# Final-pair handling in the closing join: results loaded, weighed, summed and sent in two column halves, with the tail order of the sync, scalar and vector engines adjusted

A Trainium2 kernel in raw Bass, reviewed for correctness before it was run.

## The reference

~~~python
import numpy as np
import jax
import jax.numpy as jnp
def _softmax(x, axis=-1):
    return jax.nn.softmax(x, axis=axis)
def _gelu(x):
    return jax.nn.gelu(x, approximate=True)
def _silu(x):
    return jax.nn.silu(x)
def _sigmoid(x):
    return jax.nn.sigmoid(x)
def _layernorm(x, axis=-1, eps=1e-05):
    m = jnp.mean(x, axis=axis, keepdims=True)
    v = jnp.var(x, axis=axis, keepdims=True)
    return (x - m) / jnp.sqrt(v + eps)
def _scatter_add(tgt, idx, src, axis=0):
    return tgt.at[idx].add(src)
def _segment_sum(src, seg, n):
    return jax.ops.segment_sum(src, seg, n)
kernel_name = 'mk_metaformer_d1_conv_nchw512_r4_1ee51f'
def setup_inputs(seed: int=0):
    np.random.seed(seed)
    _w = jnp.asarray
    def _rec_inputs():
        import jax
        import jax.numpy as jnp
        _gk = jax.random.key(seed)
        x = -0.000125 + 0.9999 * jax.random.normal(jax.random.fold_in(_gk, 1), (16, 128, 16, 16), jnp.float32)
        return x
    x = _rec_inputs()
    def _L0_conv_setup():
        import jax, jax.numpy as jnp
        import numpy as np
        from jax import lax
        DIM = 128
        MED = 2 * DIM
        NF = 4
        SIZE = 16
        FS = SIZE // 2 + 1
        HR = int(0.5 * DIM)
        HS = int(0.5 * DIM)
        B = 16
        def _conv1x1(x, w, b):
            return jnp.einsum('bchw,oc->bohw', x, w[:, :, 0, 0]) + b[None, :, None, None]
        def _conv3x3(x, w, b):
            return lax.conv_general_dilated(x, w, (1, 1), 'SAME') + b[None, :, None, None]
        key = jax.random.key(seed)
        ks = jax.random.split(key, 12)
        n = lambda k, shape, s=0.02: jax.random.normal(k, shape, jnp.float32) * s
        return dict(x=jax.random.normal(ks[0], (B, DIM, SIZE, SIZE), jnp.float32), w_pw1=n(ks[1], (MED, DIM)), w_pw2=n(ks[2], (DIM, MED)), star_scale=jnp.ones((1,), jnp.float32), star_bias=jnp.zeros((1,), jnp.float32), rw_fc1_w=n(ks[3], (HR, DIM, 1, 1)), rw_fc1_b=jnp.zeros((HR,), jnp.float32), rw_conv_w=n(ks[4], (HR, HR, 1, 1)), rw_conv_b=jnp.zeros((HR,), jnp.float32), rw_fc2_w=n(ks[5], (NF * MED, HR, 1, 1)), rw_fc2_b=jnp.zeros((NF * MED,), jnp.float32), sp_fc1_w=n(ks[6], (HS, DIM, 3, 3)), sp_fc1_b=jnp.zeros((HS,), jnp.float32), sp_fc2_w=n(ks[7], (NF * MED, HS, 3, 3)), sp_fc2_b=jnp.zeros((NF * MED,), jnp.float32), complex_weights=n(ks[8], (SIZE, FS, NF, 2), 0.02), spatial_weights=n(ks[9], (SIZE, SIZE, NF), 0.03))
    _L0_conv_all = _L0_conv_setup()
    _L0_conv_in = {k: v for k, v in _L0_conv_all.items() if k in ('w_pw1', 'w_pw2', 'star_scale', 'star_bias', 'rw_fc1_w', 'rw_fc1_b', 'rw_conv_w', 'rw_conv_b', 'rw_fc2_w', 'rw_fc2_b', 'sp_fc1_w', 'sp_fc1_b', 'sp_fc2_w', 'sp_fc2_b', 'complex_weights', 'spatial_weights')}
    del _L0_conv_all
    def _L0_ffn_setup():
        import jax, jax.numpy as jnp
        import numpy as np
        NUM_EXPERTS = 8
        TOP_K = 2
        key = jax.random.key(seed)
        ks = jax.random.split(key, 5)
        B, T, D, H, E = (8, 1024, 128, 384, NUM_EXPERTS)
        scale = 0.02
        x = jax.random.normal(ks[0], (B, T, D), dtype=jnp.float32)
        gate_w = jax.random.normal(ks[1], (E, D), dtype=jnp.float32) * scale
        w1 = jax.random.normal(ks[2], (E, H, D), dtype=jnp.float32) * scale
        w3 = jax.random.normal(ks[3], (E, H, D), dtype=jnp.float32) * scale
        w2 = jax.random.normal(ks[4], (E, D, H), dtype=jnp.float32) * scale
        return {'x': x, 'gate_w': gate_w, 'w1': w1, 'w3': w3, 'w2': w2}
    _L0_ffn_all = _L0_ffn_setup()
    _L0_ffn_in = {k: v for k, v in _L0_ffn_all.items() if k in ('gate_w', 'w1', 'w3', 'w2')}
    del _L0_ffn_all
    return {'x': x, 'L0_conv_w_pw1': _L0_conv_in['w_pw1'], 'L0_conv_w_pw2': _L0_conv_in['w_pw2'], 'L0_conv_star_scale': _L0_conv_in['star_scale'], 'L0_conv_star_bias': _L0_conv_in['star_bias'], 'L0_conv_rw_fc1_w': _L0_conv_in['rw_fc1_w'], 'L0_conv_rw_fc1_b': _L0_conv_in['rw_fc1_b'], 'L0_conv_rw_conv_w': _L0_conv_in['rw_conv_w'], 'L0_conv_rw_conv_b': _L0_conv_in['rw_conv_b'], 'L0_conv_rw_fc2_w': _L0_conv_in['rw_fc2_w'], 'L0_conv_rw_fc2_b': _L0_conv_in['rw_fc2_b'], 'L0_conv_sp_fc1_w': _L0_conv_in['sp_fc1_w'], 'L0_conv_sp_fc1_b': _L0_conv_in['sp_fc1_b'], 'L0_conv_sp_fc2_w': _L0_conv_in['sp_fc2_w'], 'L0_conv_sp_fc2_b': _L0_conv_in['sp_fc2_b'], 'L0_conv_complex_weights': _L0_conv_in['complex_weights'], 'L0_conv_spatial_weights': _L0_conv_in['spatial_weights'], 'L0_ffn_gate_w': _L0_ffn_in['gate_w'], 'L0_ffn_w1': _L0_ffn_in['w1'], 'L0_ffn_w3': _L0_ffn_in['w3'], 'L0_ffn_w2': _L0_ffn_in['w2']}
def reference(x, L0_conv_w_pw1, L0_conv_w_pw2, L0_conv_star_scale, L0_conv_star_bias, L0_conv_rw_fc1_w, L0_conv_rw_fc1_b, L0_conv_rw_conv_w, L0_conv_rw_conv_b, L0_conv_rw_fc2_w, L0_conv_rw_fc2_b, L0_conv_sp_fc1_w, L0_conv_sp_fc1_b, L0_conv_sp_fc2_w, L0_conv_sp_fc2_b, L0_conv_complex_weights, L0_conv_spatial_weights, L0_ffn_gate_w, L0_ffn_w1, L0_ffn_w3, L0_ffn_w2):
    import jax
    import jax.numpy as jnp
    def _L0_conv_ref(x, w_pw1, w_pw2, star_scale, star_bias, rw_fc1_w, rw_fc1_b, rw_conv_w, rw_conv_b, rw_fc2_w, rw_fc2_b, sp_fc1_w, sp_fc1_b, sp_fc2_w, sp_fc2_b, complex_weights, spatial_weights):
        import jax, jax.numpy as jnp
        import numpy as np
        from jax import lax
        DIM = 128
        MED = 2 * DIM
        NF = 4
        SIZE = 16
        FS = SIZE // 2 + 1
        HR = int(0.5 * DIM)
        HS = int(0.5 * DIM)
        B = 16
        def _conv1x1(x, w, b):
            return jnp.einsum('bchw,oc->bohw', x, w[:, :, 0, 0]) + b[None, :, None, None]
        def _conv3x3(x, w, b):
            return lax.conv_general_dilated(x, w, (1, 1), 'SAME') + b[None, :, None, None]
        Bn, _, H, W = x.shape
        r = jax.nn.relu(_conv1x1(x, rw_fc1_w, rw_fc1_b))
        r = jax.nn.relu(_conv1x1(r, rw_conv_w, rw_conv_b))
        r = _conv1x1(r, rw_fc2_w, rw_fc2_b)
        routeing = jax.nn.softmax(r.mean(axis=(2, 3)).reshape(Bn, NF, MED), axis=1)
        s = jax.nn.relu(_conv3x3(x, sp_fc1_w, sp_fc1_b))
        s = _conv3x3(s, sp_fc2_w, sp_fc2_b)
        spatial_routeing = jax.nn.softmax(s.mean(axis=(2, 3)).reshape(Bn, NF, MED), axis=1)
        xc = jnp.transpose(x, (0, 2, 3, 1))
        xp = jnp.einsum('bhwc,mc->bhwm', xc, w_pw1)
        xp = star_scale * jnp.square(jax.nn.relu(xp)) + star_bias
        xf = jnp.fft.rfft2(xp, axes=(1, 2), norm='ortho')
        cw = lax.complex(complex_weights[..., 0], complex_weights[..., 1])
        weight = jnp.einsum('bfc,hwf->bhwc', routeing.astype(cw.dtype), cw)
        spatial_weight = jnp.einsum('bfc,hwf->bhwc', spatial_routeing, spatial_weights)
        xs = jnp.fft.irfft2(xf * weight, s=(H, W), axes=(1, 2), norm='ortho')
        out = xp * spatial_weight + xs
        out = jnp.einsum('bhwm,dm->bhwd', out, w_pw2)
        return jnp.transpose(out, (0, 3, 1, 2))
    def _L0_ffn_ref(x, gate_w, w1, w3, w2):
        import jax, jax.numpy as jnp
        import numpy as np
        NUM_EXPERTS = 8
        TOP_K = 2
        B, T, D = x.shape
        E = gate_w.shape[0]
        xf = x.reshape(-1, D)
        N = xf.shape[0]
        gate_logits = xf @ gate_w.T
        weights, indices = jax.lax.top_k(gate_logits, TOP_K)
        weights = jax.nn.softmax(weights, axis=-1)
        combine = jnp.zeros((N, E), dtype=xf.dtype).at[jnp.arange(N)[:, None], indices].add(weights)
        out = jnp.zeros_like(xf)
        for e in range(E):
            h = jax.nn.silu(xf @ w1[e].T) * (xf @ w3[e].T)
            y = h @ w2[e].T
            out = out + combine[:, e:e + 1] * y
        return out.reshape(B, T, D)
    def _gn(v, G=32, eps=1e-05):
        B_, C_, H_, W_ = v.shape
        g = v.reshape(B_, G, C_ // G, H_, W_)
        m = jnp.mean(g, axis=(2, 3, 4), keepdims=True)
        s = jnp.var(g, axis=(2, 3, 4), keepdims=True)
        return ((g - m) / jnp.sqrt(s + eps)).reshape(v.shape)
    def _ln_c(v, eps=1e-06):
        m = jnp.mean(v, axis=1, keepdims=True)
        s = jnp.var(v, axis=1, keepdims=True)
        return (v - m) / jnp.sqrt(s + eps)
    def _ln_t(v, eps=1e-05):
        m = jnp.mean(v, axis=-1, keepdims=True)
        s = jnp.var(v, axis=-1, keepdims=True)
        return (v - m) / jnp.sqrt(s + eps)
    def _to_tokens(v):
        B_, C_, H_, W_ = v.shape
        return v.reshape(B_, C_, H_ * W_).transpose(0, 2, 1)
    def _from_tokens(t, like):
        B_, C_, H_, W_ = like.shape
        return t.transpose(0, 2, 1).reshape(B_, C_, H_, W_)
    x = x + _L0_conv_ref(_ln_c(x), L0_conv_w_pw1, L0_conv_w_pw2, L0_conv_star_scale, L0_conv_star_bias, L0_conv_rw_fc1_w, L0_conv_rw_fc1_b, L0_conv_rw_conv_w, L0_conv_rw_conv_b, L0_conv_rw_fc2_w, L0_conv_rw_fc2_b, L0_conv_sp_fc1_w, L0_conv_sp_fc1_b, L0_conv_sp_fc2_w, L0_conv_sp_fc2_b, L0_conv_complex_weights, L0_conv_spatial_weights)
    t = _to_tokens(x)
    t = t + _L0_ffn_ref(_ln_t(t), L0_ffn_gate_w, L0_ffn_w1, L0_ffn_w3, L0_ffn_w2)
    x = _from_tokens(t, x)
    return x
_drawn_inputs = setup_inputs
def setup_inputs(seed=0):
    import zlib
    import numpy as np
    out = dict(_drawn_inputs(seed))
    spreads = {'L0_conv_rw_fc1_b': (0.0, 0.8),
     'L0_conv_rw_conv_b': (0.0, 0.8),
     'L0_conv_rw_fc2_b': (0.0, 0.8),
     'L0_conv_sp_fc1_b': (0.0, 0.8),
     'L0_conv_sp_fc2_b': (0.0, 0.8)}
    factors = {'L0_conv_w_pw1': 8.0,
     'L0_conv_w_pw2': 8.0,
     'L0_conv_rw_fc1_w': 8.0,
     'L0_conv_rw_conv_w': 8.0,
     'L0_conv_rw_fc2_w': 8.0,
     'L0_conv_sp_fc1_w': 8.0,
     'L0_conv_sp_fc2_w': 8.0,
     'L0_conv_complex_weights': 8.0,
     'L0_conv_spatial_weights': 8.0,
     'L0_ffn_gate_w': 8.0,
     'L0_ffn_w1': 7.902,
     'L0_ffn_w3': 7.841,
     'L0_ffn_w2': 7.846}
    for name, (base, spread) in spreads.items():
        noise = np.random.default_rng([zlib.crc32(name.encode()), seed]).standard_normal(out[name].shape)
        drawn = base * np.exp(spread * noise) if base else spread * noise
        out[name] = jnp.asarray(drawn.astype(out[name].dtype))
    for name, factor in factors.items():
        out[name] = (out[name] * factor).astype(out[name].dtype)
    return out
~~~

## The kernel before

This version passed the check below.

Parts that the change does not touch are left out, as marked.

~~~python
from contextlib import ExitStack
import numpy as np
import concourse.bass as bass
from concourse import mybir
ALU = mybir.AluOpType
ACT = mybir.ActivationFunctionType
AX = mybir.AxisListType
F32 = mybir.dt.float32
F32R = mybir.dt.float32r
I32 = mybir.dt.int32
U32 = mybir.dt.uint32
F16 = mybir.dt.float16
ds = bass.ds
P = 128
DIM = 128
MED = 2 * DIM
NF = 4
SIZE = 16
FS = SIZE // 2 + 1
PIX = SIZE * SIZE
BATCH = 16
PAIRS = BATCH // 2
HALF = 64
QUART = 32
TAPS = 9
PAD = SIZE + 2
NTOK = BATCH * PIX
TILES = NTOK // P
E = 8
HID = 384
HC = HID // P
BATCHES = PAIRS // 2
B_TILES = TILES // BATCHES
BUFS = 8
Y_BUFS = 24
ROW = DIM + 2
REGION = NTOK + P
ROWS = E * REGION + E * P
RUN_TILES = (2 * NTOK + E * (P - 1)) // P
STEPS = (RUN_TILES + 1) // 2
FIRST = (0, 8, 16, 24, 40, 72)
ROUNDS = len(FIRST) - 1
EARLY_TILES = 56
NOBODY = 1000.0
X_CHUNKS = (0, 1, 3, 5, PAIRS)
RS_PAIRS = 2
LATE = PAIRS - 2
HALF_STAR = PAIRS * 512
EARLY = 6
JOIN_STEP = 31
LN_C_EPS = 1e-6
LN_T_EPS = 1e-5
def fourier_tables():
# ... lines 54 to 60 left out
    for par in range(2):
# ... lines 62 to 65 left out
        assert 2 * len(full) + len(real) == P
        for n, (ky, kx) in enumerate(full):
            th = (2 * np.pi / SIZE) * (ky * h + kx * w)
            re, im = n, n + 64
# ... lines 70 to 77 left out
            for b, cr, ci in terms:
# ... lines 79 to 81 left out
                sel[1, 1, b, par, im] += ci
        for n, (ky, kx) in enumerate(real):
            row = (len(full) + n) if n < 2 else (64 + len(full) + n - 2)
            cs = np.cos((2 * np.pi / SIZE) * (ky * h + kx * w)).ravel()
# ... lines 86 to 118 left out
def deferred(i):
    return isinstance(i, int) and i >= PAIRS - 2
def flat(ap):
    return ap.rearrange("p a n -> p (a n)")
def metaformer(nc, io):
    with ExitStack() as ctx:
        def sb(name, shape, dt=F32):
            return ctx.enter_context(nc.sbuf_tensor(name, shape, dt))
        xs_dram = nc.dram_tensor("xs_dram", (ROWS, ROW), F32).ap()
        r_dram = nc.dram_tensor("r_dram", (2, 2, 2, NF, PAIRS * 4 * P), F32).ap()
        y_dram = nc.dram_tensor("y_dram", (2 * NTOK + 2 * E * P, DIM), F32).ap()
# ... lines 130 to 137 left out
        with nc.sbuf_tensor("wp1", [P, MED], F32) as wp1:
# ... lines 139 to 154 left out
        T = sb("T", [P, TILES, DIM])
        mix = sb("mix", [P, 2, TILES])
        idx_dispatch = sb("idx_dispatch", [P, BATCHES, 2, B_TILES], U32)
        idx_scatter = sb("idx_scatter", [P, FIRST[-1]], U32)
# ... lines 159 to 167 left out
        with nc.sbuf_tensor("images", [P, 4 * PAD * PAD + PAIRS * PIX + 1024], F32) as images:
# ... lines 169 to 175 left out
        XR = images[:, 0:TILES * ROW].rearrange("p (i q r) -> p i q r", q=4, r=ROW)
# ... lines 177 to 188 left out
        RS = sb("RS", [P, 2, 2, PAIRS, P], F32R)
        q_e32 = sb("q_e32", [P, 2 * E], I32)
        spec = sb("spec", [P, 2, PAIRS, 512])
        with nc.sbuf_tensor("shared", [P, 7680], F32) as shared:
# ... lines 193 to 198 left out
        with nc.sbuf_tensor("star", [P, 2, PAIRS, 512], F32) as star, nc.sbuf_tensor("buf", [P, 8, 512], F32) as buf:
# ... lines 200 to 230 left out
        q_jcmp = qa(32 * 2 * E)
        ql = area(flat(lg[:]), 0)
        q_expert = ql(FIRST[-1])
        q_row, q_digit = ql(32), ql(32)
# ... lines 235 to 252 left out
        xg = [xg_all[:, b, 0:DIM] for b in range(BUFS)]
        xgt = [[xgt_hl[:, u, h] for h in range(2)] for u in range(2)]
        silu = [ff(HID), ff(HID)]
        hid = [[ff(HID), ff(HID)] for _ in range(2)]
        hidt = [ff(2 * HID), hidt_far]
        w1_hl = (RS[:].rearrange("p c g b m -> p (c g b m)")[:, 0:E * HID], w_lo[:, 0:E * HID])
        w3_hl = (w3_hi[:, :], w_lo[:, HALF_STAR:HALF_STAR + E * HID])
        cc = area(star_area, 0)
        ci = area(images[:, :], 0)
        cr = [area(t[:], 0) for t in (rw2, turned_b)]
        y_homes = [(ci(512), ci(512)) for _ in range(4)] + [(take(512), take(512)) for take in cr]
        y_homes += [(cc(512), cc(512)) for _ in range(PAIRS - EARLY)]
        ya, yb = ([home[k] for home in y_homes] for k in range(2))
        psum = ctx.enter_context(nc.psum_tensor("psum", [P, 8, 512], F32))
        bank = [psum[:, n, :] for n in range(8)]
        ps_tr, ps_r, ps_pw, ps_x, ps_conv = bank[0], bank[1], bank[2:4], bank[4:6], bank[6:8]
        ps_w, ps_v, ps_y = bank[0:3], (bank[3:5], bank[5:7]), bank[7]
        ps_logit = bank[6]
        ps_rank = bank[7]
        p_x, p_y, p_h1, p_h3, p_ht = bank[0], bank[1], bank[2:4], bank[4:6], psum[:, 6:8, 0:HID]
        p_turned, p_logit, p_rank = bank[0][:, 2 * P:4 * P], bank[1][:, 2 * P:2 * P + 2 * E], bank[1][:, 3 * P:4 * P]
        S = {n: ctx.enter_context(nc.semaphore(n)) for n in (
            "ident_in consts_in tab_in x_in0 x_in1 x_in2 x_in3 route_in w1_in w3_in w2_in w_hi w_lo pad_zero coef_zero mhalf_set coef_ps "
            "coef_hi coef_lo coef_in a_stats a_aggr a_eps a_rstd a_norm a_tr a_xl wp_in wp_hi wp_lo a_xc a_xp a_pw a_conv a_rw1 a_relu_s "
            "a_relu_r a_rw2 a_rsum a_rows a_relu a_sq a_star a_fold a_dft a_spec r_cols r_full r_taps r_mm "
            "r_log r_max r_sub r_exp r_sum r_rec r_norm r_hi r_lo r_out0 r_out1 r_rows0 r_rows1 b_w b_sw b_p b_cross b_u b_ud b_y "
            "b_vt b_vts b_w2 b_t b_stats b_aggr b_eps b_rstd b_shift b_norm b_turned0 b_turned1 b_tr b_tnt "
            "b_gate b_logit q_iota q_token q_tri q_dve q_ready q_exp_done q_count q_rank q_mixed q_place "
            "q_tables d_out0 d_out1 d_out2 d_out3 d_out4 pad_far pad_in f_pe f_act f_dve f_h f_silu f_hid f_ht "
            "rs_zero k_zero w_zero r_cat c_weighed c_weighed_b c_sum c_done out_sent").split()}
        S.update({f"{n}{b}": ctx.enter_context(nc.semaphore(f"{n}{b}")) for n, count in (("g_x", BUFS), ("y_out", Y_BUFS // 2))
                  for b in range(count)})
        S.update({f"c_in{i}": ctx.enter_context(nc.semaphore(f"c_in{i}")) for i in range(PAIRS)})
        def star_at(j, i):
            return flat(star[:, j, ds(i, 1), :])
        def spec_at(lo, hi, e, i):
            return flat(spec[lo:hi, e, ds(i, 1), :])
        def tiles(q):
            return range(2 * q, min(2 * q + 2, RUN_TILES))
        def round_of(j):
            return max(r for r in range(ROUNDS) if FIRST[r] <= j)
        def round_for(batch, t):
            return batch if batch == 0 or batch == 1 and t < B_TILES // 2 else batch + 1
        def rank_at(batch, n):
            at = (ps_rank if batch < 2 else p_rank)[:, 0:n * E]
            return at.rearrange("p (t e) -> p t e", e=E)
        def x_turned(q):
            return "f_pe", q + 1
        def y_made(q):
            return "f_pe", q + 5
        def x_high_done(q):
            return "f_act", q + 1
        def hidden_copied(q):
            return "f_act", q + 4
        def x_low_done(q):
            return "f_dve", q + 1
        def y_copied(q):
            return "f_dve", q + 5
        def wait_step(eng, event, q):
            if q >= 0:
                name, count = event(q)
                eng.wait_ge(S[name], count)
        def tokens(i):
            return T[:, ds(i * 4, 4), :]
        def routing_rows(s, c, copy):
            return r_dram[s, copy].rearrange("h f (c n m) -> c n (h f) m", c=2, m=P)[c]
        def routing_cols(s, c):
            at = (2 * s + c) * QUART
            return r_hl[at:at + BATCH].rearrange("n h f m -> n (h f) m").bitcast(F32)
        CONSTS = 16 * 7
        TERMS = ((0, 0), (0, 1), (1, 0))
        block = ctx.enter_context(nc.Block())
        @block.sync
        def _(sp):
# ... lines 327 to 372 left out
            rows_from = r_dram.rearrange("s d h f (x n) -> (s d h f) x n", x=4)
            for part, cols in enumerate((slice(0, RS_PAIRS * P), slice(RS_PAIRS * P, PAIRS * P))):
                sp.dma_start(rows_to[:, :, cols], rows_from[:, :, cols]).then_inc(S[f"r_rows{part}"], 16)
            for i in range(2, PAIRS):
                turn_spectrum(i, i % 2)
# ... lines 378 to 388 left out
            def load(j):
# ... lines 390 to 392 left out
                sp.dma_start(xg_all[:, j % BUFS, :], xs_dram[ds(row, P), :]).then_inc(S[f"g_x{j % BUFS}"], 16)
            y_pairs = y_dram[0:2 * NTOK, :].rearrange("(k i p q) d -> k i p (q d)", k=2, p=P, q=4)
            def load_results(i):
                for k, y in enumerate((ya[i], yb[i])):
                    sp.dma_start(y, y_pairs[k, i]).then_inc(S[f"c_in{i}"], 16)
            def first_of_round(r):
                sp.wait_ge(S["q_tables"], r + 1)
                sp.wait_ge(S[f"d_out{r}"], 16 * (B_TILES if r in (1, 2) else 2 * B_TILES))
                if r == ROUNDS - 1:
                    sp.wait_ge(S["pad_far"], 16)
                    sp.wait_ge(S["pad_in"], 16 * E)
            sp.wait_ge(S["b_cross"], 2 * PAIRS)
            sp.dma_start(w2s, io["w2"]).then_inc(S["w2_in"], 16)
            first_of_round(0)
            sp.wait_ge(S["b_vt"], 2 * PAIRS)
            for j in range(BUFS):
                load(j)
            for j in range(BUFS, RUN_TILES):
                if j == FIRST[-2] - 4:
                    pads()
                if j in FIRST:
                    first_of_round(round_of(j))
                load(j)
            def results_out(steps):
                for b in range(Y_BUFS // 2):
                    sp.wait_ge(S[f"y_out{b}"], 16 * sum(len(tiles(q)) for q in range(b, steps, Y_BUFS // 2)))
            results_out(EARLY_TILES // 2)
            for i in range(EARLY):
                load_results(i)
            out_pairs = io["out"].rearrange("(i p q) d -> i p (q d)", p=P, q=4)
            def send(i):
                sp.wait_ge(S["c_done"], i + 1)
                sp.dma_start(out_pairs[i], flat(T[:, 4 * i:4 * i + 4, :])).then_inc(S["out_sent"], 16)
            for i in range(EARLY - 1):
                send(i)
            results_out(STEPS)
            for i in range(EARLY, PAIRS):
                load_results(i)
            for i in range(EARLY - 1, PAIRS):
                send(i)
            sp.wait_ge(S["out_sent"], 16 * PAIRS)
        @block.gpsimd
        def _(pool):
            pool.memset(rwc[:, :], 0.0).then_inc(S["w_zero"], 1)
            pool.memset(sp2[:, 4], 0.0).then_inc(S["w_zero"], 1)
            pool.memset(mhalf[:, :], -0.5).then_inc(S["mhalf_set"], 1)
            pool.memset(xp[:].rearrange("p u g a b -> p (u g a b)"), 0.0).then_inc(S["pad_zero"], 1)
            pool.wait_ge(S["mhalf_set"], 1)
            def inv_std(aggr, added, done, eps, i, u):
                wait_apart(pool, S[aggr], i + 1)
                pool.tensor_scalar(var_eps[:, u, :], mv[:, u, :, 1], eps, None, ALU.add).then_inc(S[added], 1)
                wait_apart(pool, S[added], i + 1)
                pool.tensor_tensor(rstd[:, u, :], var_eps[:, u, :], mhalf[:, :], ALU.pow).then_inc(S[done], 1)
            def fold_rows(i, u):
                pool.wait_ge(S["a_star"], i * 2 + 2)
                wait_done(pool, S["a_dft"], i * 2 - 2)
                pool.tensor_tensor(fold[u][0], star_at(0, i), star_at(1, i), ALU.add).then_inc(S["a_fold"], 1)
                pool.tensor_tensor(fold[u][1], star_at(0, i), star_at(1, i), ALU.subtract)\
                    .then_inc(S["a_fold"], 1)
            def phase_a(i, u):
                if not deferred(i):
                    fold_rows(i, u)
                    inv_std("a_aggr", "a_eps", "a_rstd", LN_C_EPS, i + 2, u)
                if last(i, PAIRS):
                    fold_rows(PAIRS - 2, 0)
            inv_std("a_aggr", "a_eps", "a_rstd", LN_C_EPS, 0, 0)
            inv_std("a_aggr", "a_eps", "a_rstd", LN_C_EPS, 1, 1)
            phase_a(0, 0)
            pool.memset(coef[:].rearrange("p c k -> p (c k)").bitcast(F32), 0.0).then_inc(S["coef_zero"], 1)
            pool.memset(ones[:, :], 1.0).then_inc(S["q_tri"], 1)
            pool.memset(tri[:, :], -1.0).then_inc(S["q_tri"], 1)
            pool.wait_ge(S["q_tri"], 2)
            pool.affine_select(out=tri[:, :], in_=tri[:, :], compare_op=ALU.is_ge, fill=0.0, base=0,
                               pattern=[[-1, P]], channel_multiplier=1).then_inc(S["q_tri"], 1)
# ... lines 467 to 489 left out
            def spatial(i, u):
                for j in range(2):
                    pool.wait_ge(S["b_sw"], i * 2 + j + 1)
                    wait_done(pool, S["b_vt"], i * 2 - 2)
                    pool.tensor_tensor(u_c[u][j], star_at(j, i), sw_c[j], ALU.mult).then_inc(S["b_u"], 1)
            def spectral(i, u):
                for e in range(2):
# ... lines 497 to 499 left out
            def inv_std_tokens(i, u):
                wait_done(pool, S["b_norm"], i - 1)
                wait_apart(pool, S["b_aggr"], i + 1)
                pool.tensor_scalar(shift[:, u, :], mv[:, u, :, 0], -1.0, None, ALU.mult)
                inv_std("b_aggr", "b_eps", "b_rstd", LN_T_EPS, i, u)
                wait_apart(pool, S["b_rstd"], i + 1)
                pool.tensor_tensor(shift[:, u, :], shift[:, u, :], rstd[:, u, :], ALU.mult).then_inc(S["b_shift"], 1)
            def dispatch(n):
                for m in range(n):
# ... lines 509 to 547 left out
        def _(act):
# ... lines 549 to 602 left out
            act.wait_ge(S["r_sub"], 1)
            lg_flat = flat(lg[:])
            act.activation(lg_flat, lg_flat, ACT.Exp).then_inc(S["r_exp"], 1)
            star_relu(PAIRS - 1)
            act.wait_ge(S["r_norm"], 1)
            act.activation(flat(r_hl[:, 0]), lg_flat, ACT.Copy).then_inc(S["r_hi"], 1)
            act.wait_ge(S["r_lo"], 1)
            for c in range(2):
# ... lines 611 to 668 left out
            def hidden_copy(q):
                act.wait_ge(S["f_ht"], q + 1)
                wait_step(act, y_made, q - 2)
                n = len(tiles(q))
                return act.activation(hidt[q % 2][:, 0:n * HID].rearrange("p (n h) -> p n h", n=n), p_ht[:, 0:n, :], ACT.Copy)
            def weigh(y, k, i, t):
                cols = slice(t * DIM, (t + 1) * DIM)
                return act.activation(y[i][:, cols], y[i][:, cols], ACT.Copy,
                                      scale=mix[:, k, 4 * i + t:4 * i + t + 1])
            def weigh_results(i):
                act.wait_ge(S[f"c_in{i}"], 32)
                act.wait_ge(S["q_mixed"], 1)
                weigh(yb, 1, i, 0).then_inc(S["c_weighed_b"], 1)
                for t in range(4):
                    op = weigh(ya, 0, i, t)
                op.then_inc(S["c_weighed"], 1)
            for q in range(2):
                x_high(q).then_inc(S["f_act"], 1)
            for p in range(STEPS + 1):
                if p < STEPS:
                    for j in tiles(p):
                        gated(j)
                if p >= 1:
                    op = hidden_copy(p - 1)
                if p + 2 < STEPS:
                    op = x_high(p + 2)
                if 1 <= p < 5:
                    op = late_gate_copy(p - 1)
                op.then_inc(S["f_act"], 1)
                if p in (0, 2):
                    normalise_tokens(PAIRS - 2 + p // 2, p // 2)
                if p == 12:
                    act.wait_ge(S["q_ready"], 1)
                    act.activation(q_exp, q_diff, ACT.Exp).then_inc(S["q_exp_done"], 1)
                if JOIN_STEP <= p < JOIN_STEP + EARLY:
                    weigh_results(p - JOIN_STEP)
            for i in range(EARLY, PAIRS):
                weigh_results(i)
        @block.tensor
        def _(pe):
            pe.wait_ge(S["ident_in"], 16)
            def transposes(i, u):
                pe.wait_ge(S["a_norm"], i + 1)
                wait_done(pe, S["a_xp"], i)
                for t in range(4):
                    mm = pe.transpose(ps_tr[:, t * P:(t + 1) * P], xn[:, u, t, :], ident[:, :])
                mm.then_inc(S["a_tr"], 1)
            def star_matmul(i, u):
                pe.wait_ge(S["a_xl"], i + 1)
                for j in range(2):
                    wait_done(pe, S["a_relu"], i * 2 + j - 1)
                    for g in range(2):
                        for n, (xs, ws) in enumerate(TERMS):
                            mm = pe.matmul(ps_pw[j][:, g * MED:(g + 1) * MED],
                                           xc_hl[xs][:, u, (2 * g + j) * P:(2 * g + j + 1) * P], wp1_hl[ws][:, :],
                                           start=(n == 0), stop=(n == 2))
                    mm.then_inc(S["a_pw"], 1)
            def forward(i, u):
                for e in range(2):
                    pe.wait_ge(S["a_fold"], i * 2 + e + 1)
                    wait_done(pe, S["a_spec"], i * 2 + e - 1)
                    pe.matmul(ps_x[e][:, :], fwd[:, e, :], fold[u][e], start=True, stop=True).then_inc(S["a_dft"], 1)
            def phase_a(i, u):
                if not deferred(i):
                    star_matmul(i, u)
                if last(i, PAIRS):
                    star_matmul(PAIRS - 2, 0)
                wait_done(pe, S["a_relu_s"], i - 1)
                pe.wait_ge(S["a_xp"], i + 1)
                for t in range(TAPS):
                    for g in range(2):
                        mm = pe.matmul(ps_conv[u][HALF * g:HALF * g + HALF, 0:PIX], sp1[:, t, :],
# ... lines 741 to 760 left out
            n = 0
            for part in range(2):
                for cw, table in ((cw_a, sel), (cw_b, sel_b)):
                    mm = pe.matmul(ps_x[0][0:NF, :], cw[:, :, part], table[:, part, :], start=(n == 0), stop=(n == 3))
                    n += 1
            mm.then_inc(S["coef_ps"], 1)
# ... lines 767 to 895 left out
            def transpose_x(q):
                wait_step(pe, x_low_done, q - 1)
                for n, j in enumerate(tiles(q)):
                    pe.wait_ge(S[f"g_x{j % BUFS}"], 16 * (j // BUFS + 1))
                    mm = pe.transpose(p_x[:, n * P:(n + 1) * P], xg[j % BUFS], ident[:, :])
                return mm
            def turn(q):
                pe.wait_ge(S["f_hid"], tiles(q)[-1] + 1)
                wait_step(pe, hidden_copied, q - 1)
                for n, j in enumerate(tiles(q)):
                    for c in range(HC):
                        mm = pe.transpose(p_ht[:, n, c * P:(c + 1) * P], hid[q % 2][n][:, c * P:(c + 1) * P], ident[:, :])
                mm.then_inc(S["f_ht"], 1)
            def down(q):
                for n, j in enumerate(tiles(q)):
                    cols = ds(expert.pop(j) * DIM, DIM)
                    for c in range(HC):
# ... lines 913 to 915 left out
            def hidden(j):
# ... lines 917 to 922 left out
                wait_done(pe, S["f_hid"], j - 1)
                for n, (xs, ws) in enumerate(((0, 0), (0, 1), (1, 0))):
                    for h, w_hl in ((p_h1[j % 2], w1_hl), (p_h3[j % 2], w3_hl)):
                        mm = pe.matmul(h[:, 0:HID], xgt[j // 2 % 2][xs][:, j % 2 * P:j % 2 * P + P], w_hl[ws][:, cols],
# ... lines 927 to 966 left out
        def _(dve):
            def stats(ph, i, u):
                for t in range(4):
                    op = dve.bn_stats(st6[:, u, t, :], flat(T[:, ds(i * 4 + t, 1), :]))
                op.then_inc(S[ph + "_stats"], 1)
                wait_apart(dve, S[ph + "_stats"], i + 1)
# ... lines 973 to 975 left out
            def normalise(ph, i, u):
                dve.wait_ge(S[ph + "_rstd"], i + 1)
                for t in range(4):
                    op = dve.tensor_scalar(xn[:, u, t, :], flat(T[:, ds(i * 4 + t, 1), :]), mv[:, u, t, 0:1],
                                           rstd[:, u, t:t + 1], ALU.subtract, ALU.mult)
                op.then_inc(S[ph + "_norm"], 1)
            def star_scale(i):
# ... lines 983 to 1055 left out
            dve.scalar_tensor_tensor(out=flat(lg[:]), in0=ps_logit[:, :], scalar=1.0 / PIX, in1=route_b[:, :],
                                     op0=ALU.mult, op1=ALU.add).then_inc(S["r_log"], 1)
            lg_f = lg[:].rearrange("p f m -> p m f")
            dve.wait_ge(S["r_log"], 1)
# ... lines 1060 to 1075 left out
            def filter_products(i, u, e):
                n_p, n_s = (2, 3) if e == 0 else (4, 5)
                dve.wait_ge(S["b_w"], i * 6 + n_p + 1)
                wait_done(dve, S["b_y"], i * 2 + e - 1)
                dve.tensor_tensor(prod[e], spec_at(0, P, e, i), ps_w[n_p % 3][:, :], ALU.mult)\
                    .then_inc(S["b_p"], 1)
                dve.wait_ge(S["b_w"], i * 6 + n_s + 1)
                dve.wait_ge(S[f"b_turned{u}"], (i - u) * 16 + 32)
                dve.tensor_tensor(cross[e], turned[u][:, e, :], ps_w[n_s % 3][:, :], ALU.mult)\
                    .then_inc(S["b_cross"], 1)
            def spatial(i, u):
                for j in range(2):
                    dve.wait_ge(S["b_w"], i * 6 + j + 1)
                    wait_done(dve, S["b_vt"], i * 2 - 2)
                    dve.tensor_tensor(u_c[u][j], star_at(j, i), ps_w[j][:, :], ALU.mult).then_inc(S["b_ud"], 1)
            def residual(i, u):
                dve.wait_ge(S["b_w2"], i + 1)
# ... lines 1093 to 1106 left out
            def weight_low(n):
                dve.wait_ge(S["w_hi"], n + 1)
                for c in range(0, E * HID, 512):
                    cols = slice(c, c + 512)
                    op = dve.tensor_tensor((w1_hl, w3_hl)[n][1][:, cols], (w1_raw, w3_raw)[n][:, cols],
                                           (w1_hl, w3_hl)[n][0][:, cols].bitcast(F32), ALU.subtract)
# ... lines 1113 to 1126 left out
            def choose_place(batch, k):
# ... lines 1128 to 1133 left out
                if k in (0, 1):
                    then(dve.tensor_reduce(q_m[k][:, t0:t1], source, AX.X, ALU.max))
                    then(dve.tensor_tensor(eq, source, over_experts(q_m[k][:, t0:t1], n), ALU.is_equal))
                    then(dve.tensor_tensor(val, eq, over_tiles(q_rev, n), ALU.mult))
                    then(dve.tensor_reduce(q_pos[:, 0:n], val, AX.X, ALU.max))
                    if k == 0:
                        dve.tensor_copy(best, q_pos[:, 0:n].rearrange("p (i q) -> p i q", q=4))
                    then(dve.tensor_tensor(one_hot(k, n), over_tiles(q_rev, n), over_experts(q_pos[:, 0:n], n), ALU.is_equal))
                    if k == 0:
                        then(dve.scalar_tensor_tensor(out=l2, in0=one_hot(0, n), scalar=-3.0e38, in1=source,
                                                      op0=ALU.mult, op1=ALU.add))
            def choose_count(batch):
                n = B_TILES
# ... lines 1147 to 1167 left out
            def place_rest(batch):
                n = B_TILES
                then(dve.tensor_tensor(q_sel[:, 0:2 * n * E].rearrange("p (k t e) -> p k t e", k=2, e=E),
                                       q_oh[:, 0:2 * n * E].rearrange("p (k t e) -> p k t e", k=2, e=E),
                                       by_tile(q_slot, n).unsqueeze(1).to_broadcast([P, 2, n, E]), ALU.mult))
                then(dve.tensor_reduce(q_pos[:, 0:2 * n], q_sel[:, 0:2 * n * E].rearrange("p (n e) -> p n e", e=E), AX.X, ALU.add))
                dve.tensor_copy(idx_dispatch[:, batch], q_pos[:, 0:2 * n].rearrange("p (k t) -> p k t", k=2))\
# ... lines 1175 to 1180 left out
            def table_numbers(r):
# ... lines 1182 to 1193 left out
                then(dve.tensor_tensor(new, have, q_used[:, 0:parts], ALU.subtract))
                then(dve.tensor_tensor_scan(end, q_one[:, 0:parts], new, 0.0, ALU.mult, ALU.add))
                then(dve.scalar_tensor_tensor(out=step, in0=q_used[:, 1:parts + 1], scalar=float(REGION), in1=have,
                                              op0=ALU.add, op1=ALU.subtract))
                if whole:
                    then(dve.tensor_scalar(step[:, E - 1:E], step[:, E - 1:E], float(-E * REGION), None, ALU.add))
                    then(dve.tensor_scalar(step[:, 2 * E - 1:2 * E], have[:, 2 * E - 1:2 * E], -1.0, float(REGION),
                                           ALU.mult, ALU.add))
                past = by_part(q_jcmp, n, parts)
                number = q_expert[:, FIRST[r]:FIRST[r + 1]]
# ... lines 1204 to 1206 left out
                if whole:
                    then(dve.tensor_scalar(q_digit, number, float(E), float(-E), ALU.is_ge, ALU.mult))
                    then(dve.tensor_tensor(number, number, q_digit, ALU.add))
                then(dve.scalar_tensor_tensor(out=q_digit[0:1, 0:n], in0=number[0:1, :], scalar=float(E - 1),
                                              in1=q_power[0:1, 0:n], op0=ALU.min, op1=ALU.mult))
                then(dve.tensor_reduce(q_wordf[0:1, 0:n // BUFS], q_digit[0:1, 0:n].rearrange("p (n b) -> p n b", b=BUFS),
                                       AX.X, ALU.add))
                then(dve.tensor_copy(tile_experts[0:1, FIRST[r] // BUFS:FIRST[r + 1] // BUFS], q_wordf[0:1, 0:n // BUFS]))
                then(dve.tensor_scalar(number, number, -1.0, float(E), ALU.mult, ALU.add))
            def table_rows(r):
                n = FIRST[r + 1] - FIRST[r]
                parts = 2 * E if r == ROUNDS - 1 else E
                past = by_part(q_jcmp, n, parts)
                then(dve.tensor_tensor(past, past, q_step[:, 0:parts].unsqueeze(1).to_broadcast([P, n, parts]), ALU.mult))
                then(dve.tensor_reduce(q_row[:, 0:n], past, AX.X, ALU.add))
                dve.scalar_tensor_tensor(out=tile_rows[0:1, FIRST[r]:FIRST[r + 1]], in0=q_row[0:1, 0:n],
# ... lines 1223 to 1225 left out
                if r + 1 < ROUNDS:
                    then(dve.tensor_tensor(q_end[:, 0:E], q_end[:, 0:E], q_new[:, 0:E], ALU.subtract))
                    then(dve.tensor_scalar(q_end[:, 0:E], q_end[:, 0:E], -1.0, float(n * P), ALU.mult, ALU.add))
                    then(dve.scalar_tensor_tensor(out=q_end[:, 0:E], in0=q_end[:, 0:E], scalar=0.0, in1=q_new[:, 0:E],
                                                  op0=ALU.max, op1=ALU.min))
# ... lines 1231 to 1261 left out
            def slots(q):
                g = slice(tiles(q)[0], tiles(q)[-1] + 1)
                b = slice(2 * q % BUFS, 2 * q % BUFS + len(tiles(q)))
                other = q_other[:, 2 * q % B_TILES:2 * q % B_TILES + len(tiles(q))]
                then(dve.tensor_tensor(other, xg_all[:, b, DIM + 1], q_expert[:, g], ALU.not_equal))
                dve.scalar_tensor_tensor(out=idx_scatter[:, g], in0=other, scalar=float(NTOK),
                                         in1=xg_all[:, b, DIM], op0=ALU.mult, op1=ALU.add)
            def x_low(q):
                wait_step(dve, x_high_done, q)
# ... lines 1271 to 1273 left out
            def gate_product(j):
                dve.wait_ge(S["f_silu"], j + 1)
                if j % 2 == 0:
                    wait_done(dve, S["f_ht"], j // 2 - 1)
                dve.tensor_tensor(hid[j // 2 % 2][j % 2], silu[j % 2], p_h3[j % 2][:, 0:HID], ALU.mult).then_inc(S["f_hid"], 1)
            def y_copy(q):
                wait_step(dve, y_made, q)
# ... lines 1281 to 1283 left out
            def mixtures():
                dve.wait_ge(S["q_exp_done"], 1)
                then(dve.tensor_scalar(q_den, q_exp, 1.0, None, ALU.add))
                then(dve.reciprocal(mix[:, 0, :], q_den))
                dve.tensor_tensor(mix[:, 1, :], q_exp, mix[:, 0, :], ALU.mult).then_inc(S["q_mixed"], 1)
                dve.wait_ge(S["q_mixed"], 1)
            def second_expert(i):
                dve.wait_ge(S[f"c_in{i}"], 32)
                for t in range(1, 4):
                    tile = T[:, 4 * i + t, :]
                    dve.scalar_tensor_tensor(out=tile, in0=yb[i][:, t * DIM:(t + 1) * DIM],
                                             scalar=mix[:, 1, 4 * i + t:4 * i + t + 1], in1=tile,
                                             op0=ALU.mult, op1=ALU.add)
                dve.wait_ge(S["c_weighed_b"], i + 1)
                dve.tensor_tensor(T[:, 4 * i, :], T[:, 4 * i, :], yb[i][:, 0:DIM], ALU.add).then_inc(S["c_sum"], 1)
            def first_expert(i):
                dve.wait_ge(S["c_sum"], i + 1)
                dve.wait_ge(S["c_weighed"], i + 1)
                tiles = flat(T[:, 4 * i:4 * i + 4, :])
                dve.tensor_tensor(tiles, tiles, ya[i], ALU.add).then_inc(S["c_done"], 1)
            for q in range(2):
                x_low(q).then_inc(S["f_dve"], 1)
            table_numbers(1)
            for p in range(STEPS + 2):
# ... lines 1308 to 1322 left out
                    dve.wait_ge(S["b_logit"], PAIRS - 2)
                    choose_place(2, 0)
                if p == 2:
                    choose_place(2, 1)
                    choose_count(2)
                if p == 3:
                    place_rest(2)
                    table_numbers(2)
                if p == 4:
                    table_rows(2)
                if p == 5:
                    table_numbers(3)
                if p == 6:
                    table_rows(3)
                if p == 7:
                    dve.wait_ge(S["b_logit"], PAIRS + 2)
                    choose_place(3, 0)
                if p == 8:
                    choose_place(3, 1)
                    choose_count(3)
                    dve.tensor_tensor(q_diff, q_m[1], q_m[0], ALU.subtract).then_inc(S["q_ready"], 1)
                if p == 9:
                    place_rest(3)
                if p == 10:
                    table_numbers(4)
                if p == 11:
                    table_rows(4)
                if p == 13:
                    mixtures()
                if JOIN_STEP <= p < JOIN_STEP + EARLY:
                    if p > JOIN_STEP:
                        first_expert(p - JOIN_STEP - 1)
                    second_expert(p - JOIN_STEP)
            for i in range(EARLY, PAIRS):
                second_expert(i)
                first_expert(i - 1)
            first_expert(PAIRS - 1)
def layouts(x, L0_conv_w_pw1, L0_conv_w_pw2, L0_conv_star_scale, L0_conv_star_bias, L0_conv_rw_fc1_w,
            L0_conv_rw_fc1_b, L0_conv_rw_conv_w, L0_conv_rw_conv_b, L0_conv_rw_fc2_w, L0_conv_rw_fc2_b,
            L0_conv_sp_fc1_w, L0_conv_sp_fc1_b, L0_conv_sp_fc2_w, L0_conv_sp_fc2_b, L0_conv_complex_weights,
            L0_conv_spatial_weights, L0_ffn_gate_w, L0_ffn_w1, L0_ffn_w3, L0_ffn_w2):
    c = np.ascontiguousarray
    forward, inverse, sel = fourier_tables()
    cw = L0_conv_complex_weights.reshape(SIZE * FS, NF, 2)
    route_b = np.stack([L0_conv_rw_fc2_b.reshape(NF, 2, P), L0_conv_sp_fc2_b.reshape(NF, 2, P)]).transpose(0, 2, 1, 3)
    return {
        "x": c(x.transpose(0, 2, 3, 1).reshape(PAIRS, 4, P, DIM).transpose(0, 2, 1, 3).reshape(NTOK, DIM)),
        "ident": np.eye(P, dtype=np.float32), "pads": pad_rows_table(),
        "fwd": c(forward), "inv": c(inverse),
        "sel_a": c(sel[:P].reshape(P, 2, 4 * P)), "sel_b": c(sel[P:].reshape(SIZE * FS - P, 2, 4 * P)),
        "sp1": c(L0_conv_sp_fc1_w.transpose(1, 2, 3, 0).reshape(DIM, TAPS, HALF)),
        "rw1": c(L0_conv_rw_fc1_w[:, :, 0, 0].T),
        "rwc": c(L0_conv_rw_conv_w[:, :, 0, 0].T),
        "route1_b": c(np.tile(np.stack([L0_conv_sp_fc1_b, L0_conv_rw_fc1_b, L0_conv_rw_conv_b], axis=1), (2, 1))),
        "route_b": c(np.repeat(route_b.reshape(4, NF * P), QUART, axis=0)),
        "sp2_even": c(L0_conv_sp_fc2_w.transpose(1, 2, 3, 0).reshape(HALF, TAPS, NF * MED)[:, 0::2]),
        "sp2_odd": c(L0_conv_sp_fc2_w.transpose(1, 2, 3, 0).reshape(HALF, TAPS, NF * MED)[:, 1::2]),
        "rw2": c(L0_conv_rw_fc2_w[:, :, 0, 0].T),
        "wp1": c(L0_conv_w_pw1.T),
        "wp2": c(L0_conv_w_pw2.T.reshape(2, P, DIM).transpose(1, 0, 2)),
        "star_sb": np.concatenate([L0_conv_star_scale, L0_conv_star_bias]),
        "gate": c(L0_ffn_gate_w.T),
        "cw_a": c(cw[:P]), "cw_b": c(cw[P:]),
        "sw_rows": c(L0_conv_spatial_weights.reshape(PIX, NF).T),
        "w1": c(L0_ffn_w1.transpose(2, 0, 1).reshape(DIM, E * HID)),
        "w3": c(L0_ffn_w3.transpose(2, 0, 1).reshape(DIM, E * HID)),
        "w2": c(L0_ffn_w2.reshape(E, DIM, HC, P).transpose(3, 2, 0, 1).reshape(P, HC, E * DIM)),
    }
def kernel(**inputs):
    import concourse.bacc as bacc
# ... lines 1393 to 1395 left out
    io = {k: nc.dram_tensor(f"in_{k}", a.shape, mybir.dt.from_np(a.dtype), kind="ExternalInput").ap()
          for k, a in arrays.items()}
    io["out"] = nc.dram_tensor("out", (NTOK, DIM), F32, kind="ExternalOutput").ap()
# ... lines 1399 to 1403 left out
~~~

## The change

The change shortens the tail after the last expert tile. The last pair's two result arrays are loaded in column halves, so weighing, addition and the output DMA of the first half can run while the second half is still arriving. The Scalar engine now weighs only the `ya` side of that pair, and the Vector engine folds in all four `yb` tiles itself. Pair `EARLY - 1` is also finished and sent before the wait for the remaining expert steps.

~~~diff
--- before.py
+++ after.py
@@ -282,8 +282,9 @@
             "rs_zero k_zero w_zero r_cat c_weighed c_weighed_b c_sum c_done out_sent").split()}
         S.update({f"{n}{b}": ctx.enter_context(nc.semaphore(f"{n}{b}")) for n, count in (("g_x", BUFS), ("y_out", Y_BUFS // 2))
                   for b in range(count)})
         S.update({f"c_in{i}": ctx.enter_context(nc.semaphore(f"c_in{i}")) for i in range(PAIRS)})
+        halves = (slice(0, 2 * DIM), slice(2 * DIM, 4 * DIM))
         def star_at(j, i):
             return flat(star[:, j, ds(i, 1), :])
         def spec_at(lo, hi, e, i):
             return flat(spec[lo:hi, e, ds(i, 1), :])
@@ -422,16 +423,24 @@
             out_pairs = io["out"].rearrange("(i p q) d -> i p (q d)", p=P, q=4)
             def send(i):
                 sp.wait_ge(S["c_done"], i + 1)
                 sp.dma_start(out_pairs[i], flat(T[:, 4 * i:4 * i + 4, :])).then_inc(S["out_sent"], 16)
-            for i in range(EARLY - 1):
+            for i in range(EARLY):
                 send(i)
             results_out(STEPS)
-            for i in range(EARLY, PAIRS):
+            for i in range(EARLY, PAIRS - 1):
                 load_results(i)
-            for i in range(EARLY - 1, PAIRS):
+            i = PAIRS - 1
+            for part in halves:
+                for k, y in enumerate((ya[i], yb[i])):
+                    sp.dma_start(y[:, part], y_pairs[k, i][:, part]).then_inc(S[f"c_in{i}"], 16)
+            for i in range(EARLY, PAIRS - 1):
                 send(i)
-            sp.wait_ge(S["out_sent"], 16 * PAIRS)
+            for h, part in enumerate(halves):
+                sp.wait_ge(S["c_done"], PAIRS + h)
+                sp.dma_start(out_pairs[PAIRS - 1][:, part], flat(T[:, 4 * PAIRS - 4:4 * PAIRS, :])[:, part])\
+                    .then_inc(S["out_sent"], 16)
+            sp.wait_ge(S["out_sent"], 16 * (PAIRS + 1))
         @block.gpsimd
         def _(pool):
             pool.memset(rwc[:, :], 0.0).then_inc(S["w_zero"], 1)
             pool.memset(sp2[:, 4], 0.0).then_inc(S["w_zero"], 1)
@@ -701,10 +710,16 @@
                     act.wait_ge(S["q_ready"], 1)
                     act.activation(q_exp, q_diff, ACT.Exp).then_inc(S["q_exp_done"], 1)
                 if JOIN_STEP <= p < JOIN_STEP + EARLY:
                     weigh_results(p - JOIN_STEP)
-            for i in range(EARLY, PAIRS):
+            for i in range(EARLY, PAIRS - 1):
                 weigh_results(i)
+            i = PAIRS - 1
+            for h in range(2):
+                act.wait_ge(S[f"c_in{i}"], 32 * (h + 1))
+                for t in (2 * h, 2 * h + 1):
+                    op = weigh(ya, 0, i, t)
+                op.then_inc(S["c_weighed"], 1)
         @block.tensor
         def _(pe):
             pe.wait_ge(S["ident_in"], 16)
             def transposes(i, u):
@@ -1352,12 +1367,25 @@
                 if JOIN_STEP <= p < JOIN_STEP + EARLY:
                     if p > JOIN_STEP:
                         first_expert(p - JOIN_STEP - 1)
                     second_expert(p - JOIN_STEP)
-            for i in range(EARLY, PAIRS):
+            first_expert(EARLY - 1)
+            for i in range(EARLY, PAIRS - 1):
                 second_expert(i)
-                first_expert(i - 1)
-            first_expert(PAIRS - 1)
+                first_expert(i)
+            i = PAIRS - 1
+            for h, part in enumerate(halves):
+                dve.wait_ge(S[f"c_in{i}"], 32 * (h + 1))
+                for t in (2 * h, 2 * h + 1):
+                    tile = T[:, 4 * i + t, :]
+                    op = dve.scalar_tensor_tensor(out=tile, in0=yb[i][:, t * DIM:(t + 1) * DIM],
+                                                  scalar=mix[:, 1, 4 * i + t:4 * i + t + 1], in1=tile,
+                                                  op0=ALU.mult, op1=ALU.add)
+                op.then_inc(S["c_sum"], 1)
+                dve.wait_ge(S["c_sum"], PAIRS + h)
+                dve.wait_ge(S["c_weighed"], PAIRS + h)
+                tiles_half = flat(T[:, 4 * i:4 * i + 4, :])[:, part]
+                dve.tensor_tensor(tiles_half, tiles_half, ya[i][:, part], ALU.add).then_inc(S["c_done"], 1)
 def layouts(x, L0_conv_w_pw1, L0_conv_w_pw2, L0_conv_star_scale, L0_conv_star_bias, L0_conv_rw_fc1_w,
             L0_conv_rw_fc1_b, L0_conv_rw_conv_w, L0_conv_rw_conv_b, L0_conv_rw_fc2_w, L0_conv_rw_fc2_b,
             L0_conv_sp_fc1_w, L0_conv_sp_fc1_b, L0_conv_sp_fc2_w, L0_conv_sp_fc2_b, L0_conv_complex_weights,
             L0_conv_spatial_weights, L0_ffn_gate_w, L0_ffn_w1, L0_ffn_w3, L0_ffn_w2):
~~~

## The check

The check is the build for the chip, then a run in the instruction-level simulator with its race detector on. The run must end, and the outputs must be finite and agree with the reference within bounds. The ways it can end:

A. it passes
B. a data race: two accesses to the same memory (SBUF, PSUM or DRAM) that nothing orders, a PSUM bank conflict among them
C. a semaphore race: a wait that different increments can meet, or an increment or clear that is not ordered with a wait and can change what the wait sees
D. deadlock or hang: instructions wait on each other for ever, whether the build finds the cycle, the simulator stops, or the run times out
E. NaN or inf turns up in an output or on the way
F. wrong values: finite, but they differ from the reference by more than the check allows
G. a read of memory that was never written or still holds another tile's data, or an access out of bounds
H. the build refuses the kernel: no space, an operand or instruction that the hardware rules do not allow, or a check of the builder such as low-precision accumulation
I. the chip stops the program with an error

## The review, before the run

**Completion of the split loads (highest risk).** `c_in7` now serves four DMAs, issued back to back on the SP queue with no wait between them: `sp.dma_start(y[:, part], y_pairs[k, i][:, part]).then_inc(S[f"c_in{i}"], 16)`. The order is ya half 0, yb half 0, ya half 1, yb half 1, for a total of 64. ACT and DVE both wait `S[f"c_in{i}"], 32 * (h + 1)`, so 32 and then 64.

The wait at 64 needs every increment and is sound. The wait at 32 is meant to say that both halves numbered 0 have landed. The Trainium skill's page "DMA: Bandwidth & Descriptors" says that a DMA's 16 increments come from up to 16 engines finishing independently, and that completion is not FIFO per issuing queue.

A possible sum is 16 from ya half 0, 15 from yb half 0 and 1 from ya half 1. That makes 32 with part of yb half 0 still in flight. DVE would then read `yb[i][:, t * DIM:(t + 1) * DIM]` early. In the same way ACT could rewrite `ya` in place under a DMA that is still writing it.

The old code put two DMAs on each `c_in{i}` and waited for their full 32, so no subset was ever awaited. Elsewhere the file gives back-to-back DMAs their own semaphores when they are awaited apart: `r_rows{part}` for two parts on this same queue, `x_in0` to `x_in3`, and `d_out{r}`. Nothing in the change supplies that separation. No later line closes this suspicion, since both engines use the same wait.

**Compute semaphore counts.** Pairs 0 to 6 leave `c_sum`, `c_weighed` and `c_done` at 7, one per pair as `first_expert` presumes. The halves bring each to 8 and 9. The waits are `PAIRS + h`, 8 and 9, on DVE and on SP's `c_done`. These agree. `c_weighed_b` stops at 7, and the last pair does not wait on it.

**Output count.** Seven whole sends and two halves give 9 × 16, matching `16 * (PAIRS + 1)`. Only the total is awaited.

**Deadlock.** `send(5)` now precedes `results_out(STEPS)` and needs `c_done` at 6. RUN_TILES is 71 and STEPS is 36. `second_expert(5)` runs at p = 36 and `first_expert(EARLY - 1)` comes right after the DVE loop, before any wait on `c_in6`. Pair 5 was loaded earlier. All tile loads are already issued, so the remaining steps do not need SP. No cycle is found.

**Reuse of homes.** Pairs 6 and 7 land in the star area, which the low weights occupied. Their loads still follow `results_out(STEPS)`, so the expert matmuls and scatters are finished by then.

**T.** SP reads columns 0:256 of the last pair while DVE writes 256:512. The ranges are disjoint, and each send follows its own `c_done`.

**Same-engine reads on DVE.** The add reads what the two preceding operations wrote. `c_sum` is attached to the second of them and awaited before the add.

**Mixture weights.** The dropped `q_mixed` wait on ACT is covered by seven earlier calls of `weigh_results` on that in-order engine. DVE waits for it inside `mixtures()`.

**Shapes and numerics.** `halves` covers 0:256 and 256:512. Tiles `2 * h` and `2 * h + 1` match those columns on both engines. The values stay fp32, with the yb product fused into the add for tile 0 as for the others. No PSUM or new allocation is involved, and every read half is loaded.

The place that deserves the least trust is the intermediate wait at 32 on `c_in7`. A checker that assumed in-order completion within the SP queue would let it through; one that follows increments per DMA would report that different increments can meet it. It could also surface as an unordered access to `ya` or `yb`.

Chances: A 13%, B 9%, C 73%, D 1%, E 0.5%, F 1%, G 1%, H 1%, I 0.5%.

Forecast: C

## The result

The version failed with a semaphore race.

~~~text
SemaphoreRace: Activation (I-2520) waits for semaphore $247 c_in7 >= 32, which can be met by SP (I-891) (incremented it to 16), SP (I-892) (incremented it to 32) and also by SP (I-893) (incremented it to 48), SP (I-894) (incremented it to 64): on hardware the wait may pass after either.
~~~

## The repair

A later version passed the same check. Against the failing version:

~~~diff
--- before.py
+++ after.py
@@ -276,19 +276,19 @@
             "coef_hi coef_lo coef_in a_stats a_aggr a_eps a_rstd a_norm a_tr a_xl wp_in wp_hi wp_lo a_xc a_xp a_pw a_conv a_rw1 a_relu_s "
             "a_relu_r a_rw2 a_rsum a_rows a_relu a_sq a_star a_fold a_dft a_spec r_cols r_full r_taps r_mm "
             "r_log r_max r_sub r_exp r_sum r_rec r_norm r_hi r_lo r_out0 r_out1 r_rows0 r_rows1 b_w b_sw b_p b_cross b_u b_ud b_y "
             "b_vt b_vts b_w2 b_t b_stats b_aggr b_eps b_rstd b_shift b_norm b_turned0 b_turned1 b_tr b_tnt "
             "b_gate b_logit q_iota q_token q_tri q_dve q_ready q_exp_done q_count q_rank q_mixed q_place "
             "q_tables d_out0 d_out1 d_out2 d_out3 d_out4 pad_far pad_in f_pe f_act f_dve f_h f_silu f_hid f_ht "
             "rs_zero k_zero w_zero r_cat c_weighed c_weighed_b c_sum c_done out_sent").split()}
         S.update({f"{n}{b}": ctx.enter_context(nc.semaphore(f"{n}{b}")) for n, count in (("g_x", BUFS), ("y_out", Y_BUFS // 2))
                   for b in range(count)})
-        S.update({f"c_in{i}": ctx.enter_context(nc.semaphore(f"c_in{i}")) for i in range(PAIRS)})
+        S.update({f"c_in{i}": ctx.enter_context(nc.semaphore(f"c_in{i}")) for i in range(PAIRS + 1)})
         halves = (slice(0, 2 * DIM), slice(2 * DIM, 4 * DIM))
         def star_at(j, i):
             return flat(star[:, j, ds(i, 1), :])
         def spec_at(lo, hi, e, i):
             return flat(spec[lo:hi, e, ds(i, 1), :])
         def tiles(q):
             return range(2 * q, min(2 * q + 2, RUN_TILES))
         def round_of(j):
             return max(r for r in range(ROUNDS) if FIRST[r] <= j)
@@ -424,21 +424,21 @@
             def send(i):
                 sp.wait_ge(S["c_done"], i + 1)
                 sp.dma_start(out_pairs[i], flat(T[:, 4 * i:4 * i + 4, :])).then_inc(S["out_sent"], 16)
             for i in range(EARLY):
                 send(i)
             results_out(STEPS)
             for i in range(EARLY, PAIRS - 1):
                 load_results(i)
             i = PAIRS - 1
-            for part in halves:
+            for h, part in enumerate(halves):
                 for k, y in enumerate((ya[i], yb[i])):
-                    sp.dma_start(y[:, part], y_pairs[k, i][:, part]).then_inc(S[f"c_in{i}"], 16)
+                    sp.dma_start(y[:, part], y_pairs[k, i][:, part]).then_inc(S[f"c_in{i + h}"], 16)
             for i in range(EARLY, PAIRS - 1):
                 send(i)
             for h, part in enumerate(halves):
                 sp.wait_ge(S["c_done"], PAIRS + h)
                 sp.dma_start(out_pairs[PAIRS - 1][:, part], flat(T[:, 4 * PAIRS - 4:4 * PAIRS, :])[:, part])\
                     .then_inc(S["out_sent"], 16)
             sp.wait_ge(S["out_sent"], 16 * (PAIRS + 1))
         @block.gpsimd
         def _(pool):
@@ -709,19 +709,19 @@
                 if p == 12:
                     act.wait_ge(S["q_ready"], 1)
                     act.activation(q_exp, q_diff, ACT.Exp).then_inc(S["q_exp_done"], 1)
                 if JOIN_STEP <= p < JOIN_STEP + EARLY:
                     weigh_results(p - JOIN_STEP)
             for i in range(EARLY, PAIRS - 1):
                 weigh_results(i)
             i = PAIRS - 1
             for h in range(2):
-                act.wait_ge(S[f"c_in{i}"], 32 * (h + 1))
+                act.wait_ge(S[f"c_in{i + h}"], 32)
                 for t in (2 * h, 2 * h + 1):
                     op = weigh(ya, 0, i, t)
                 op.then_inc(S["c_weighed"], 1)
         @block.tensor
         def _(pe):
             pe.wait_ge(S["ident_in"], 16)
             def transposes(i, u):
                 pe.wait_ge(S["a_norm"], i + 1)
                 wait_done(pe, S["a_xp"], i)
@@ -1368,19 +1368,19 @@
                     if p > JOIN_STEP:
                         first_expert(p - JOIN_STEP - 1)
                     second_expert(p - JOIN_STEP)
             first_expert(EARLY - 1)
             for i in range(EARLY, PAIRS - 1):
                 second_expert(i)
                 first_expert(i)
             i = PAIRS - 1
             for h, part in enumerate(halves):
-                dve.wait_ge(S[f"c_in{i}"], 32 * (h + 1))
+                dve.wait_ge(S[f"c_in{i + h}"], 32)
                 for t in (2 * h, 2 * h + 1):
                     tile = T[:, 4 * i + t, :]
                     op = dve.scalar_tensor_tensor(out=tile, in0=yb[i][:, t * DIM:(t + 1) * DIM],
                                                   scalar=mix[:, 1, 4 * i + t:4 * i + t + 1], in1=tile,
                                                   op0=ALU.mult, op1=ALU.add)
                 op.then_inc(S["c_sum"], 1)
                 dve.wait_ge(S["c_sum"], PAIRS + h)
                 dve.wait_ge(S["c_weighed"], PAIRS + h)
                 tiles_half = flat(T[:, 4 * i:4 * i + 4, :])[:, part]
~~~

## Which parts matter

Each of these was run through the same check:

- only the part of the repair at lines 285 to 285 (from `S.update({f"c_in{i}": ctx.enter_context(nc.semaphore(f"c_in{i}")) for `) of the failing version: failed with a semaphore race, as before
- the repair without its part at lines 433 to 435 (from `for part in halves:`) of the failing version: failed with a semaphore race, as before
- the repair without its part at lines 718 to 718 (from `act.wait_ge(S[f"c_in{i}"], 32 * (h + 1))`) of the failing version: deadlocked ("DeadlockException: Deadlock detected! / simulate(): machine quiescent with 8 timeline(s) still parked — deadlock: /   core 0 I-2523: parked on SemWait { wait: SyncWait { sync_type: semaphore, id: 247, ant_name: Some("c_in7"), wait_mode: sem_ge_imm, wait_value: Some(64), wait_reg: None }, receive_overhead_ns: 8 }")
- the repair without its part at lines 1377 to 1377 (from `dve.wait_ge(S[f"c_in{i}"], 32 * (h + 1))`) of the failing version: deadlocked ("DeadlockException: Deadlock detected! / simulate(): machine quiescent with 7 timeline(s) still parked — deadlock: /   core 0 I-8864: parked on SemWait { wait: SyncWait { sync_type: semaphore, id: 247, ant_name: Some("c_in7"), wait_mode: sem_ge_imm, wait_value: Some(64), wait_reg: None }, receive_overhead_ns: 7 }")

## Why

**The fault.** In the failing version all four loads of the last pair raise one semaphore. With `i = PAIRS - 1` = 7, the loop `for part in halves:` over `for k, y in enumerate((ya[i], yb[i])):` issues `sp.dma_start(y[:, part], y_pairs[k, i][:, part]).then_inc(S[f"c_in{i}"], 16)` four times. No wait stands between them. The order is ya half 0, yb half 0, ya half 1, yb half 1, so in issue order the count goes 16, 32, 48, 64.

ACT then runs `act.wait_ge(S[f"c_in{i}"], 32 * (h + 1))`. Its only wait for 32 on `c_in7` is the trip h = 0, since `weigh_results` no longer runs for pair 7. That wait is meant to say that both halves numbered 0 have landed.

The number 32 does not say which increments made it up. Sixteen from ya half 0, fifteen from yb half 0 and one from ya half 1 also make 32, with part of yb half 0 still in flight. The message lists the four whole increments: 16 and 32 come from SP I-891 and I-892, 48 and 64 from I-893 and I-894, and "on hardware the wait may pass after either".

The earlier version put two DMAs on `c_in7` and waited for their full 32, so no partial sum was awaited. The wait for 64 at h = 1 needs every increment and is sound in itself.

**The repair.** Four places work together.

- Line 285 creates one more semaphore, `c_in8`. Run alone it failed as before, because nothing used it.
- Lines 433 to 435 send half h to `c_in{i + h}`. Without them the race remained, since all four DMAs still raised `c_in7`.
- Line 718 makes ACT wait for 32 on each half's own semaphore. Without it, SP issues the loads first and raises `c_in7` only to 32. ACT comes later to its h = 1 wait for 64 on `c_in7` and stays there. The holder is no instruction still to come: the missing 32 went to `c_in8`.
- Line 1377 does the same on DVE. Without it, DVE parks at its h = 1 wait for 64 on `c_in7`, so `c_done` stops at 8 and SP's later wait for 9 cannot pass.

This cures the fault. Each `c_in` semaphore now receives exactly two DMAs, 32 in all, and each wait on one asks for that full total, so a passed wait means both of its loads have landed.

The new send order, the `out_sent` total, the `c_sum`, `c_weighed` and `c_done` counts, and the dropped `c_weighed_b` step for pair 7 are the same in the version that passed. They have nothing to do with the fault.

**Not settled.** The message names only ACT's wait. DVE's wait for 32 has the same form, but no run shows it reported. No run shows stale data being read. The text of the races in the two partial runs marked "as before" is not printed.

## On a chip

Harm is possible on a chip: the Trainium skill's page "DMA: Bandwidth & Descriptors" describes two in-flight DMAs sharing a semaphore, where a later one's early engine completions fill the count, and reports that in one test program on trn2 part of a freshly landed chunk still read stale. Here DVE could add unlanded `yb` data, or ACT could rewrite `ya` while its load is still writing, giving wrong values in the last pair. This kernel was not shown running on a chip.

## The review in hindsight

The review forecast C and was right. The step that decided it was counting four unseparated DMAs onto `c_in7`, 64 in all, against a wait at 32. It then wrote out a sum that breaks the intended meaning: "16 from ya half 0, 15 from yb half 0 and 1 from ya half 1".

It separated the wait at 64, which needs everything, from the wait at 32, which does not. It also pointed to `r_rows{part}` as the file's own pattern of one semaphore per part, which is the form the repair took.

The counts it cleared (`c_sum`, `c_weighed`, `c_done`, `out_sent`) and its finding of no deadlock agree with the repaired version, which keeps those lines and passed. It allowed that the fault might instead surface as an unordered access to `ya` or `yb`. The run reported the semaphore first, and nothing shown says whether the other report would have followed.

## What to carry to other kernels

When one DMA is split into parts so that consumers can start early, give each part that is awaited separately its own semaphore, and wait for that semaphore's full total. When the DMAs on a semaphore are issued with no wait between them, a wait below the count to which all of them will bring it does not say which transfers have fully landed, even when all were issued from one queue. When a semaphore is split, change the producer and every consumer together: in the runs above, one consumer left waiting for the old total turned the race into a deadlock.
